# A change to a kernel

A Trainium2 kernel in raw Bass. Each change is traced through the code before it is run; then its result is given, and at the end why.

## The inputs

From the reference program:

~~~python
kernel_name = 'mk_vit_tower_d2_tok_img1024_r4_66972a'
~~~

The reference program's inputs, by name, type and shape:

~~~text
x: float32 [64, 3, 96, 96]
L0_tok_cls_token: float32 [1, 1, 256]
L0_tok_cls_pos_embedding: float32 [1, 1, 256]
L0_tok_ln1_g: float32 [768]
L0_tok_ln1_b: float32 [768]
L0_tok_W: float32 [768, 256]
L0_tok_bias: float32 [256]
L0_tok_ln2_g: float32 [256]
L0_tok_ln2_b: float32 [256]
L0_attn_wq: float32 [256, 256]
L0_attn_bq: float32 [256]
L0_attn_wk: float32 [256, 256]
L0_attn_bk: float32 [256]
L0_attn_wv: float32 [256, 256]
L0_attn_bv: float32 [256]
L0_attn_wp: float32 [256, 256]
L0_attn_bp: float32 [256]
L0_ffn_w1: float32 [1024, 256]
L0_ffn_conv_w: float32 [1024, 1, 3]
L0_ffn_conv_b: float32 [1024]
L0_ffn_w2: float32 [256, 1024]
L1_attn_Wq: float32 [256, 256]
L1_attn_bq: float32 [256]
L1_attn_Wk: float32 [256, 256]
L1_attn_bk: float32 [256]
L1_attn_Wv: float32 [256, 256]
L1_attn_bv: float32 [256]
L1_attn_Wo: float32 [256, 256]
L1_attn_bo: float32 [256]
L1_attn_rel_bias: float32 [257, 16]
L1_ffn_Wr: float32 [256, 16]
L1_ffn_br: float32 [16]
L1_ffn_W1: float32 [16, 256, 512]
L1_ffn_b1: float32 [16, 512]
L1_ffn_W2: float32 [16, 512, 256]
L1_ffn_b2: float32 [16, 256]
~~~

## The kernel

This version passes the check below. Parts that the changes do not touch are left out, as marked.

~~~python
from contextlib import ExitStack
import numpy as np
import concourse.bass as bass
from concourse import mybir
F32 = mybir.dt.float32
BF16 = mybir.dt.bfloat16
U32 = mybir.dt.uint32
I32 = mybir.dt.int32
ALU = mybir.AluOpType
ACT = mybir.ActivationFunctionType
AX = mybir.AxisListType
P = 128
B, C, IMG, PATCH = 64, 3, 96, 16
HP = IMG // PATCH
NP = HP * HP
T = NP + 1
D = 256
FP = C * PATCH * PATCH
KF = FP // P
H, DH = 16, 16
QH = 64 // DH
FH = 1024
MH = FH // P
E, EH = 16, 512
EPS = 1e-5
MAGIC = 1.5 * 2.0 ** 23
NI = 8
NB = B // NI
CTX = 2
ITERS = NB // CTX
NT = NI * T
J = 3
R = (NT + J - 1) // J
NTP = J * R
NPB = NI * NP
RP = NPB // J
NPAIR = NI // 2
HT = H * T
GH = 3
G = 6
GK = GH * T
PR = 64 + T
Y0 = 2 * PR
DV = DH + 1
COLS = NB * J
PAIRS = 2 * B * T
TILES = (PAIRS + E * (P - 1)) // P
SLOTS = TILES * P
NROWS = SLOTS + P
class Bag:
    pass
def phase(nc, fn, *args):
    with ExitStack() as c:
        used = []
        def sem(name):
            used.append(c.enter_context(nc.semaphore(name)))
            return used[-1]
        fn(nc, c, sem, *args)
        numbers = sorted(s.num for s in used)
        with nc.Block() as block:
            @block.gpsimd
            def _(g):
                start = 0
                for i in range(1, len(numbers) + 1):
                    if i == len(numbers) or numbers[i] != numbers[i - 1] + 1:
                        g.sem_clear(range(numbers[start], numbers[i - 1] + 1))
                        start = i
def group_col(g):
    return GK * g if g < G - 1 else HT - GK
def build(nc, d, out):
    h0 = nc.dram_tensor("tokens_d", (B * T + P, D), F32, kind="Internal").ap()
    base_d = nc.dram_tensor("base_d", (COLS, R, D), F32, kind="Internal").ap()
    xs_d = nc.dram_tensor("xs_d", (NROWS, D), F32, kind="Internal").ap()
    os_d = nc.dram_tensor("os_d", (NROWS, D), F32, kind="Internal").ap()
    b1_d = nc.dram_tensor("b1_d", (3, E * EH), BF16, kind="Internal").ap()
    b2_d = nc.dram_tensor("b2_d", (3, E * D), BF16, kind="Internal").ap()
    with ExitStack() as ctx:
        def sb(name, shape, dt=F32):
            return ctx.enter_context(nc.sbuf_tensor(name, shape, dt))
        k = Bag()
        k.ident = sb("ident", [P, P])
        k.ident_bf = sb("ident_bf", [P, P], BF16)
        k.ones = sb("ones", [P, P])
        k.xn = sb("xn", [R, COLS, D])
        k.logits = sb("logits", [R, COLS, E])
        k.ps = ctx.enter_context(nc.psum_tensor("ps", [P, 8, 512], F32))
        with ExitStack() as tower_ctx:
            def sbt(name, shape, dt=F32):
                return tower_ctx.enter_context(nc.sbuf_tensor(name, shape, dt))
            k.half = sbt("half", [P, J])
            k.attn = []
            for l in range(2):
                a = Bag()
                a.w = sbt(f"attn_w{l}", [P, 4, 2, D])
                a.qb, a.kb, a.vb = (sbt(f"attn_{n}b{l}", [P, 2]) for n in "qkv")
                a.ob = sbt(f"attn_ob{l}", [P, D])
                a.bias = sbt(f"score_bias{l}", [P, HT])
                k.attn.append(a)
            k.rot = sbt("rot", [P, P])
            k.cos, k.sin = sbt("cos", [P, T]), sbt("sin", [P, T])
            k.head_mask = sbt("head_mask", [P, QH])
            k.value_mask = sbt("value_mask", [GK, H])
            k.w1 = sbt("w1", [P, 2, FH], BF16)
            k.w2 = sbt("w2", [P, MH, D], BF16)
            k.wunit = sbt("wunit", [P, 2])
            k.conv = sbt("conv", [P, MH, 4])
            k.wr = sbt("wr", [P, 2, E])
            k.br = sbt("br", [P, E])
            phase(nc, setup_embed, d, k, h0, xs_d, os_d, b1_d, b2_d)
            phase(nc, tower, k, h0, base_d)
        phase(nc, experts, d, k, base_d, xs_d, os_d, b1_d, b2_d, out)
def setup_embed(nc, ctx, sem, d, k, h0, xs_d, os_d, b1_d, b2_d):
    def sb(name, shape, dt=F32):
        return ctx.enter_context(nc.sbuf_tensor(name, shape, dt))
    wp = sb("wp", [P, KF, D])
# ... lines 116 to 119 left out
    out_bias = sb("out_bias", [RP, D])
    g2, b2, pos = sb("g2", [RP, D]), sb("b2", [RP, D]), sb("pos", [RP, J, D])
    cls, cls_pos = sb("cls", [B, D]), sb("cls_pos", [B, D])
    zero = sb("zero", [P, D])
    rel_rev = sb("rel_rev", [P, H, T])
    wt = [sb("w1_raw", [P, 2 * FH]), sb("w2_raw", [P, MH * D])]
    wq = [sb("w1_round", [P, 2 * FH]), sb("w2_round", [P, MH * D])]
    wsum, wscale = sb("wsum", [P, 2]), sb("wscale", [P, 2])
    eb = [sb("eb1", [E, EH]), sb("eb2", [E, D])]
    ebr = [sb("eb1_rest", [E, EH]), sb("eb2_rest", [E, D])]
    ebp = [[sb(f"eb{n + 1}_part{i}", [E, (EH, D)[n]], BF16) for i in range(3)] for n in range(2)]
    loads = [
        (k.ident[:, :], d.ident), (wp[:, :, :], d.W.rearrange("(k p) n -> p k n", p=P)),
        (g1[:, :], d.ln1_g), (b1[:, :], d.ln1_b), (bias_row[:, :], d.tok_bias.unsqueeze(0)),
        (g2[:, :], d.ln2_g.unsqueeze(0).broadcast_to([RP, D])), (b2[:, :], d.ln2_b.unsqueeze(0).broadcast_to([RP, D])),
        (pos[:, :, :], d.pos), (cls[:, :], d.cls.unsqueeze(0).broadcast_to([B, D])),
# ... lines 136 to 149 left out
    loaded, rel_loaded, filled = sem("loaded"), sem("rel_loaded"), sem("filled")
# ... lines 151 to 156 left out
    with nc.Block() as block:
        @block.sync
        def _(sp):
            for dst, src in loads:
                sp.dma_start(dst, src).then_inc(loaded, 16)
            sp.wait_ge(rel_clear, 1)
            rel = bass.AP(d.relT.tensor, 128 - (T - 1), [[1, T], [2 * 128 + 1, H], [1, T]])
            for o in (0, 64):
                sp.dma_start(rel_rev[o:o + T, :, :], rel).then_inc(rel_loaded, 16)
            sp.wait_ge(const_set, 5)
            sp.dma_start(h0[B * T:B * T + P, :], zero[:, :]).then_inc(filled, 16)
            sp.dma_start(xs_d.rearrange("(a p) n -> p a n", p=P),
                         zero[:, :].unsqueeze(1).broadcast_to([P, NROWS // P, D])).then_inc(filled, 16)
            sp.dma_start(os_d[SLOTS:NROWS, :], zero[:, :]).then_inc(filled, 16)
            sp.wait_ge(cls_done, 1)
            sp.dma_start(h0[0:B * T, :].rearrange("(b t) n -> b t n", t=T)[:, 0, :], cls[:, :]).then_inc(filled, 16)
            for n, dst in enumerate((b1_d, b2_d)):
                for i in range(3):
                    sp.wait_ge(split, 5 * n + (1, 3, 5)[i])
                    sp.dma_start(dst[i, :].rearrange("(e n) -> e n", e=E), ebp[n][i][:, :]).then_inc(split_out, 16)
            sp.wait_ge(filled, 16 * 4)
            sp.wait_ge(split_out, 16 * 6)
        @block.gpsimd
        def _(g):
            g.memset(rel_rev[:, :, :], 0.0).then_inc(rel_clear, 1)
            g.memset(k.ones[:, :], 1.0).then_inc(const_set, 1)
            g.memset(mean_w[:, :], 1.0 / FP).then_inc(const_set, 1)
            g.memset(zero[:, :], 0.0).then_inc(const_set, 1)
            g.memset(k.half[:, :], -0.5).then_inc(const_set, 1)
            g.wait_ge(rel_loaded, 32)
            rr = rel_rev[:, :, :]
            back = bass.AP(rr.tensor, T - 1, [list(rr.ap[0]), [T, H], [-1, T]])
            g.tensor_copy(k.attn[1].bias[:, :].rearrange("p (h t) -> p h t", h=H), back).then_inc(rel_done, 1)
        @block.vector
        def _(v):
            v.wait_ge(loaded, 16 * len(loads))
            v.tensor_copy(k.ident_bf[:, :], k.ident[:, :]).then_inc(const_set, 1)
            for i in range(KF):
                v.tensor_scalar(wc[:, i, 0:D], wp[:, i, :], g1[:, i:i + 1], None, ALU.mult).then_inc(gained, 1)
            v.memset(wc[:, :, D:D + 1], 1.0).then_inc(gained, 1)
            v.tensor_add(cls[:, :], cls[:, :], cls_pos[:, :]).then_inc(cls_done, 1)
            v.tensor_tensor(pos[:, :, :], pos[:, :, :], b2[:, :].unsqueeze(1).broadcast_to([RP, J, D]), ALU.add)\
                .then_inc(pos_done, 1)
            for n in range(2):
                v.tensor_reduce(wsum[:, n:n + 1], wt[n][:, :], AX.X, ALU.add, apply_absolute_value=True)\
                    .then_inc(wsum_done, 1)
            v.wait_ge(mean_mm, 1)
            v.tensor_tensor(wc[:, :, 0:D], wc[:, :, 0:D], k.ps[:, 0, 0:D].unsqueeze(1).broadcast_to([P, KF, D]),
                            ALU.subtract).then_inc(centred, 1)
            v.wait_ge(bias_mm, 1)
            v.tensor_copy(out_bias[:, :], k.ps[0:RP, 1, 0:D]).then_inc(centred, 1)
            v.wait_ge(wsum_mm, 1)
            v.tensor_scalar(wsum[:, :], k.ps[:, 2, 0:2], 1.0 / (D * FH), 1e-5, ALU.mult, ALU.max).then_inc(wq_step, 1)
            v.wait_ge(wq_step, 1)
            v.reciprocal(wscale[:, :], wsum[:, :]).then_inc(wq_step, 1)
            v.wait_ge(wq_step, 2)
            v.reciprocal(k.wunit[:, :], wscale[:, :]).then_inc(wq_step, 1)
            for n, dst in enumerate((k.w1[:, :, :], k.w2[:, :, :])):
                v.tensor_scalar(wq[n][:, :], wt[n][:, :], wscale[:, n:n + 1], MAGIC, ALU.mult, ALU.add)\
                    .then_inc(wq_step, 1)
                v.wait_ge(wq_step, 4 + 3 * n)
                v.tensor_scalar(wq[n][:, :], wq[n][:, :], MAGIC, -1.0, ALU.subtract, ALU.max).then_inc(wq_step, 1)
                v.wait_ge(wq_step, 5 + 3 * n)
                v.tensor_scalar(dst.rearrange("p k n -> p (k n)"), wq[n][:, :], 1.0, None, ALU.min)\
                    .then_inc(wq_step, 1)
            for n in range(2):
                v.tensor_copy(ebp[n][0][:, :], eb[n][:, :]).then_inc(split, 1)
                v.wait_ge(split, 5 * n + 1)
                v.tensor_tensor(ebr[n][:, :], eb[n][:, :], ebp[n][0][:, :], ALU.subtract).then_inc(split, 1)
                v.wait_ge(split, 5 * n + 2)
                v.tensor_copy(ebp[n][1][:, :], ebr[n][:, :]).then_inc(split, 1)
                v.wait_ge(split, 5 * n + 3)
                v.tensor_tensor(ebr[n][:, :], ebr[n][:, :], ebp[n][1][:, :], ALU.subtract).then_inc(split, 1)
                v.wait_ge(split, 5 * n + 4)
                v.tensor_copy(ebp[n][2][:, :], ebr[n][:, :]).then_inc(split, 1)
        @block.scalar
        def _(a):
            a.wait_ge(loaded, 16 * len(loads))
            for l in range(2):
                a.mul(k.attn[l].qb[:, :], k.attn[l].qb[:, :], DH ** -0.5).then_inc(q_scaled, 1)
        @block.tensor
        def _(t):
            t.wait_ge(const_set, 5)
            t.wait_ge(loaded, 16 * len(loads))
            t.wait_ge(gained, KF)
            for i in range(KF):
                mm = t.matmul(k.ps[:, 0, 0:D], mean_w[:, :], wc[:, i, 0:D], start=(i == 0), stop=(i == KF - 1))
            mm.then_inc(mean_mm, 1)
            for i in range(KF):
                t.matmul(k.ps[0:RP, 1, 0:D], b1[:, i:i + 1].broadcast_to([P, RP]), wp[:, i, :],
                         start=(i == 0), stop=False)
            t.matmul(k.ps[0:RP, 1, 0:D], k.ones[0:1, 0:RP], bias_row[:, :], start=False, stop=True)\
                .then_inc(bias_mm, 1)
            t.wait_ge(wsum_done, 2)
            t.matmul(k.ps[:, 2, 0:2], k.ones[:, :], wsum[:, :], start=True, stop=True).then_inc(wsum_mm, 1)
    cs = []
# ... lines 253 to 262 left out
        c.norm, c.powers, c.stored = sem(f"e_norm{s}"), sem(f"e_powers{s}"), sem(f"stored{s}")
        c.z_done, c.tok_done = sem(f"z_done{s}"), sem(f"tok_done{s}")
        cs.append(c)
    ps = k.ps
    NORM = 9
    PIECES = 10
# ... lines 269 to 276 left out
        def _(sp):
            def load(c, it):
                sp.dma_start(c.x[:, :, :], d.x[:, bass.ds(it * (CTX * NPB) + c.s * NPB, NPB)]
                             .rearrange("(k p) n -> p k n", p=P)).then_inc(c.x_loaded, 16)
            for c in cs:
                load(c, 0)
            def body(it, last):
                for c in cs:
                    if not last:
                        sp.wait_ge(c.prod_mm, it + 1)
                        load(c, it + 1)
                for c in cs:
                    sp.wait_ge(c.tok_done, it + 1)
                    for j in range(J):
                        for row, n, img, s in pieces(j):
                            sp.dma_start(h0[bass.ds(it * (CTX * NI * T) + ((c.s * NI + img) * T + 1 + s), n), :],
                                         c.tok[row:row + n, j, :]).then_inc(c.stored, 16)
            with sp.Fori(0, ITERS - 1) as it:
                body(it, False)
            body(ITERS - 1, True)
            for c in cs:
                sp.wait_ge(c.stored, 16 * PIECES * ITERS)
        @block.scalar
        def _(a):
            with a.Fori(0, ITERS) as it:
                for c in cs:
                    a.wait_ge(c.x_loaded, it * 16 + 16)
                    for i in range(KF):
                        a.activation(c.xx[:, i, :], c.x[:, i, :], ACT.Square).then_inc(c.squared, 1)
        @block.tensor
        def _(t):
            def body(it, first):
                for c in cs:
                    t.wait_ge(c.x_loaded, it * 16 + 16)
                    if not first:
                        t.wait_ge(c.z_done, it)
                    for j in range(J):
                        for i in range(KF):
                            t.matmul(ps[0:RP, 4 * c.s + j, 0:D + 1], c.x[:, i, RP * j:RP * j + RP], wc[:, i, :],
                                     start=(i == 0), stop=(i == KF - 1))
                    t.wait_ge(c.squared, it * KF + KF)
                    for j in range(J):
                        for i in range(KF):
                            mm = t.matmul(ps[0:RP, 4 * c.s + 3, j:j + 1], c.xx[:, i, RP * j:RP * j + RP],
                                          k.ones[:, 0:1], start=(i == 0), stop=(i == KF - 1))
                    mm.then_inc(c.prod_mm, 1)
            body(0, True)
            with t.Fori(1, ITERS) as it:
                body(it, False)
        @block.gpsimd
        def _(g):
            def body(it, first):
                for c in cs:
                    g.wait_ge(c.norm, it * NORM + 4)
                    g.tensor_tensor(c.rstd[:, :], c.var[:, :], k.half[0:RP, :], ALU.pow).then_inc(c.powers, 1)
                for c in cs:
                    g.wait_ge(c.norm, it * NORM + 7)
                    g.tensor_tensor(c.rstd[:, :], c.var[:, :], k.half[0:RP, :], ALU.pow).then_inc(c.powers, 1)
                for c in cs:
                    g.wait_ge(c.norm, it * NORM + 9)
                    if not first:
                        g.wait_ge(c.stored, it * (16 * PIECES))
                    g.tensor_tensor(c.tok[:, :, :], c.z[:, :, :], pos[:, :, :], ALU.add).then_inc(c.tok_done, 1)
            body(0, True)
            with g.Fori(1, ITERS) as it:
                body(it, False)
# ... lines 343 to 390 left out
def tower(nc, ctx, sem, k, h0, base_d):
    def sb(name, shape, dt=F32):
        return ctx.enter_context(nc.sbuf_tensor("t_" + name, shape, dt))
    SIGNALS = dict(
# ... lines 395 to 407 left out
    cs = []
    for s in range(CTX):
        c = Bag()
        c.s, c.sem = s, {n: sem(f"{n}_{s}") for n in SIGNALS}
        c.ps = k.ps[:, 4 * s:4 * s + 4, :]
        c.h, c.hb, c.xh, c.qf = (sb(f"{n}{s}", [R, J, D]) for n in ("h", "hb", "xh", "qf"))
# ... lines 414 to 417 left out
        c.xt = sb(f"xt{s}", [P, 2, NTP])
# ... lines 419 to 452 left out
    def wait(eng, c, it, name, n):
        eng.wait_ge(c.sem[name], it * SIGNALS[name] + n)
# ... lines 455 to 457 left out
    LENGTH = dict(project0=30.0, attend0=38.0, ffn=50.0, project1=26.0, attend1=40.0)
    STAGES = tuple(LENGTH)
# ... lines 460 to 476 left out
        first, last = STAGES[0], STAGES[-1]
        together(stages(cs[0], [(n, 0) for n in STAGES]),
                 stages(cs[1], [(n, 0) for n in STAGES[:-1]], LENGTH[first]))
# ... lines 480 to 483 left out
    PAIR_SPAN = NPAIR + 2.5
    def sync_program(sp):
        def load(c, it):
            row = it * (CTX * NT) + c.s * NT
            sp.dma_start(c.h_in[:, :, :], h0[bass.ds(row, NTP), :].rearrange("(j p) n -> p j n", p=R))\
                .then_inc(c.sem["h_loaded"], 16)
# ... lines 490 to 494 left out
        def body(it, first, last):
            for c in cs:
                if c is b and not first:
                    store(b, it - 1)
                if not last:
                    wait(sp, c, it, "h_bias", 1)
                    load(c, it + 1)
            store(a, it)
# ... lines 503 to 724 left out
    def gpsimd_program(g):
        def power(c, it, n):
            wait(g, c, it, "ln", 4 * n + 3)
            g.tensor_tensor(c.rstd[:, :], c.var[:, :], k.half[0:R, :], ALU.pow).then_inc(c.sem["ln_power"], 1)
# ... lines 729 to 744 left out
        def stage(name, c, it):
# ... lines 746 to 761 left out
            if l == 1:
                yield (NPAIR + 1.8) / PAIR_SPAN
                power(c, it, 3)
                yield 1.0
                wait(g, c, it, "ln", 16)
                g.tensor_copy(k.xn[:, bass.ds(it * (CTX * J) + c.s * J, J), :], c.xh[:, :, :])\
                    .then_inc(c.sem["xn_kept"], 1)
                wait(g, c, it, "logit", 1)
                wait(g, c, it, "xn_kept", 1)
                g.tensor_tensor(c.base[:, :, :], c.h[:, :, :], c.xh[:, :, :], ALU.add).then_inc(c.sem["base"], 1)
        run(g, stage)
    def scalar_program(a):
        def evacuate_x(c, it, n):
            wait(a, c, it, "xt_mm", max(n, 1))
            a.activation(c.xt[:, :, :], c.ps[:, 0:2, 0:NTP], ACT.Copy).then_inc(c.sem["xt"], 1)
        def queries_keys(c, it, l):
            w = k.attn[l]
# ... lines 779 to 854 left out
    def tensor_program(t):
# ... lines 856 to 1009 left out
        def stage(name, c, it):
# ... lines 1011 to 1038 left out
            if l == 1:
                yield (NPAIR + 2.1) / PAIR_SPAN
                transpose_x(c, it, 3)
                yield (NPAIR + 2.3) / PAIR_SPAN
                wait(t, c, it, "xt", 3)
                for j in range(J):
                    for f in range(2):
# ... lines 1046 to 1052 left out
        block.gpsimd(gpsimd_program)
        block.scalar(scalar_program)
        block.tensor(tensor_program)
def experts(nc, ctx, sem, d, k, base_d, xs_d, os_d, b1_d, b2_d, out):
    def sb(name, shape, dt=F32):
        return ctx.enter_context(nc.sbuf_tensor(name, shape, dt))
    ew1 = sb("ew1", [P, E, 2, EH])
    ew2 = sb("ew2", [P, E, EH // P, D])
    eb1, eb2 = sb("eb1_rows", [3, E, EH], BF16), sb("eb2_rows", [3, E, D], BF16)
    ones_bf = sb("ones_bf", [P, P], BF16)
    w1, w2 = sb("weight1", [R, COLS]), sb("weight2", [R, COLS])
    dest = [sb("dest1", [R, COLS], U32), sb("dest2", [R, COLS], U32)]
    tile_expert = sb("tile_expert", [1, TILES], I32)
    ew_loaded, eb_loaded = sem("ew_loaded"), sem("eb_loaded")
    scattered = [sem("scattered1"), sem("scattered2")]
    ps = k.ps
    with ExitStack() as dctx:
        def sbd(name, shape, dt=F32):
            return dctx.enter_context(nc.sbuf_tensor(name, shape, dt))
        big = [R, COLS, E]
        pr, pr2, ta, tb = (sbd(n, big) for n in ("probs", "probs_rest", "tmp_a", "tmp_b"))
        oh = [sbd("choice1", big), sbd("choice2", big)]
        both = sbd("both", big, BF16)
# ... lines 1076 to 1078 left out
        rank, upto, valid, spare, tile_no = (sbd("rank", [R, E]), sbd("upto", [R, R]), sbd("valid", [R, COLS]),
                                             sbd("spare", [R, 2, COLS]), sbd("tile_no", [1, TILES]))
        upto_bf = sbd("upto_bf", [R, R], BF16)
        t_loaded, step, expo, counted, dests = sem("t_loaded"), sem("step"), sem("expo"), sem("counted"), sem("dests")
        experts_known = sem("experts_known")
        tables = [(rank[:, :], d.rank), (upto[:, :], d.upto), (valid[:, :], d.valid), (spare[:, :, :], d.spare),
                  (tile_no[:, :], d.tile_no)]
        with nc.Block() as block:
            @block.sync
            def _(sp):
                for dst, src in tables:
                    sp.dma_start(dst, src).then_inc(t_loaded, 16)
                for n, (dst, src) in enumerate(((eb1, b1_d), (eb2, b2_d))):
                    sp.dma_start(dst[:, :, :].rearrange("i e n -> i (e n)"), src).then_inc(eb_loaded, 16)
                for e in range(E):
                    sp.dma_start(ew1[:, e, :, :], d.W1[e].rearrange("(k p) n -> p k n", p=P)).then_inc(ew_loaded, 16)
                for e in range(E):
                    sp.dma_start(ew2[:, e, :, :], d.W2[e].rearrange("(k p) n -> p k n", p=P)).then_inc(ew_loaded, 16)
            @block.scalar
            def _(a):
                a.wait_ge(step, 2)
                a.activation(pr[:, :, :], pr[:, :, :], ACT.Exp).then_inc(expo, 1)
            @block.tensor
            def _(t):
                t.wait_ge(t_loaded, 16 * len(tables))
                t.wait_ge(counted, 1)
                flat = both[:, :, :].rearrange("p c e -> p (c e)")
                t.matmul(ps[0:R, 0, 0:COLS * E], upto_bf[:, :], flat, start=True, stop=True).then_inc(counted, 1)
                t.matmul(ps[0:R, 1, 0:COLS * E], ones_bf[0:R, 0:R], flat, start=True, stop=True).then_inc(counted, 1)
            @block.vector
            def _(v):
# ... lines 1110 to 1179 left out
                for n in range(2):
                    did(v.tensor_tensor(dst[:, :, :], src[:, :, :], oh[n][:, :, :], ALU.mult))
                    did(v.tensor_reduce(red[:, :], dst[:, :, :], AX.X, ALU.add))
                    v.tensor_tensor(dest[n][:, :], red[:, :], spare[:, n, :], ALU.add).then_inc(dests, 1)
                    v.wait_ge(dests, n + 1)
            @block.gpsimd
            def _(g):
                for n in range(2):
                    g.wait_ge(dests, n + 1)
                    for i in range(COLS):
                        g.indirect_dma_start(xs_d, bass.IndirectOffsetOnAxis(ap=dest[n][:, i:i + 1], axis=0),
                                             k.xn[:, i, :], None).then_inc(scattered[n], 16)
                for n in range(2):
                    g.wait_ge(scattered[n], 16 * COLS)
    cs = []
    for s in range(2):
        c = Bag()
        c.s = s
        c.x, c.xt = sb(f"mx{s}", [P, D]), sb(f"mxt{s}", [P, 2, P])
        c.h, c.ht, c.o = sb(f"mh{s}", [P, EH]), sb(f"mht{s}", [P, EH]), sb(f"mo{s}", [P, D])
        c.x_in, c.x_turned, c.xt_ready = sem(f"x_in{s}"), sem(f"x_turned{s}"), sem(f"xt_ready{s}")
        c.h_mm, c.gelu, c.h_turned, c.ht_ready = sem(f"h_mm{s}"), sem(f"gelu{s}"), sem(f"h_turned{s}"), sem(f"ht_ready{s}")
        c.o_mm, c.o_ready, c.o_out = sem(f"o_mm{s}"), sem(f"o_ready{s}"), sem(f"o_out{s}")
        c.ps = ps[:, 4 * s:4 * s + 4, :]
        cs.append(c)
    N = TILES // 2
    with nc.Block() as block:
        @block.sync
        def _(sp):
            def load(c, it):
                sp.dma_start(c.x[:, :], xs_d[bass.ds(it * (2 * P) + c.s * P, P), :]).then_inc(c.x_in, 16)
            for c in cs:
                load(c, 0)
            def body(it, last):
                for c in cs:
                    if not last:
                        sp.wait_ge(c.x_turned, it + 1)
                        load(c, it + 1)
                for c in cs:
                    sp.wait_ge(c.o_ready, it + 1)
                    sp.dma_start(os_d[bass.ds(it * (2 * P) + c.s * P, P), :], c.o[:, :]).then_inc(c.o_out, 16)
            with sp.Fori(0, N - 1) as it:
                body(it, False)
            body(N - 1, True)
            for c in cs:
                sp.wait_ge(c.o_out, 16 * N)
        @block.tensor
        def _(t):
            t.wait_ge(ew_loaded, 16 * 2 * E)
            t.wait_ge(eb_loaded, 32)
            def body(it, first):
                experts_of = []
                for c in cs:
                    t.wait_ge(c.x_in, it * 16 + 16)
                    for f in range(2):
                        tr = t.transpose(c.ps[:, 0, P * f:P * f + P], c.x[:, P * f:P * f + P], k.ident[:, :])
                    tr.then_inc(c.x_turned, 1)
                for c in cs:
                    e = t.value_load(tile_expert[0:1, bass.ds(it * 2 + c.s, 1)], min_val=0, max_val=E - 1)
                    experts_of.append(e)
                    t.matmul(c.ps[:, 1, :], ones_bf[0:3, :], eb1[:, bass.ds(e, 1), :].rearrange("i o n -> i (o n)"),
                             start=True, stop=False)
                    t.wait_ge(c.xt_ready, it + 1)
                    for f in range(2):
                        mm = t.matmul(c.ps[:, 1, :], c.xt[:, f, :],
                                      ew1[:, bass.ds(e, 1), f, :].rearrange("p o n -> p (o n)"),
                                      start=False, stop=(f == 1))
                    mm.then_inc(c.h_mm, 1)
                for c in cs:
                    t.wait_ge(c.gelu, it + 1)
                    for f in range(4):
                        tr = t.transpose(c.ps[:, 2, P * f:P * f + P], c.h[:, P * f:P * f + P], k.ident[:, :])
                    tr.then_inc(c.h_turned, 1)
                for c, e in zip(cs, experts_of):
                    if not first:
                        t.wait_ge(c.o_ready, it)
                    t.matmul(c.ps[:, 3, 0:D], ones_bf[0:3, :], eb2[:, bass.ds(e, 1), :].rearrange("i o n -> i (o n)"),
                             start=True, stop=False)
                    t.wait_ge(c.ht_ready, it + 1)
                    for f in range(4):
                        mm = t.matmul(c.ps[:, 3, 0:D], c.ht[:, P * f:P * f + P],
                                      ew2[:, bass.ds(e, 1), f, :].rearrange("p o n -> p (o n)"),
                                      start=False, stop=(f == 3))
                    mm.then_inc(c.o_mm, 1)
            body(0, True)
            with t.Fori(1, N) as it:
                body(it, False)
        @block.scalar
        def _(a):
            with a.Fori(0, N) as it:
                for c in cs:
                    a.wait_ge(c.h_mm, it + 1)
                    a.activation(c.h[:, :], c.ps[:, 1, :], ACT.Gelu).then_inc(c.gelu, 1)
        @block.vector
        def _(v):
            def body(it, first):
                for c in cs:
                    v.wait_ge(c.x_turned, it + 1)
                    v.tensor_copy(c.xt[:, :, :].rearrange("p f n -> p (f n)"), c.ps[:, 0, 0:2 * P]).then_inc(c.xt_ready, 1)
                for c in cs:
                    v.wait_ge(c.h_turned, it + 1)
                    v.tensor_copy(c.ht[:, :], c.ps[:, 2, :]).then_inc(c.ht_ready, 1)
                for c in cs:
                    v.wait_ge(c.o_mm, it + 1)
                    if not first:
                        v.wait_ge(c.o_out, it * 16)
                    v.tensor_copy(c.o[:, :], c.ps[:, 3, 0:D]).then_inc(c.o_ready, 1)
            body(0, True)
            with v.Fori(1, N) as it:
                body(it, False)
    NBUF = 6
    ob = [[ew1[0:R, i, n, 0:D] for i in range(NBUF)] for n in range(2)]
    res = [ew1[0:R, i, 0, D:2 * D] for i in range(NBUF)]
    got = [sem(f"got{i}") for i in range(NBUF)]
    based = [sem(f"based{i}") for i in range(NBUF)]
    first_add, summed = sem("first_add"), sem("summed")
    stored = [sem(f"final{i}") for i in range(NBUF)]
    out_rows = out.rearrange("b t n -> (b t) n")
    with nc.Block() as block:
        @block.gpsimd
        def _(g):
            for i in range(COLS):
                b = i % NBUF
                if i >= NBUF:
                    g.wait_ge(summed, i - NBUF + 1)
                for n in range(2):
                    g.indirect_dma_start(ob[n][b], None, os_d,
                                         bass.IndirectOffsetOnAxis(ap=dest[n][:, i:i + 1], axis=0)).then_inc(got[b], 16)
        @block.sync
        def _(sp):
            for i in range(COLS):
                b = i % NBUF
                if i >= NBUF:
                    sp.wait_ge(stored[b], 16 * (i // NBUF))
                sp.dma_start(res[b], base_d[i]).then_inc(based[b], 16)
        @block.vector
        def _(v):
            for i in range(COLS):
                b = i % NBUF
                v.wait_ge(based[b], 16 * (i // NBUF + 1))
                v.wait_ge(got[b], 32 * (i // NBUF + 1))
                v.scalar_tensor_tensor(res[b], ob[0][b], w1[:, i:i + 1], res[b], ALU.mult, ALU.add)\
                    .then_inc(first_add, 1)
                v.wait_ge(first_add, i + 1)
                v.scalar_tensor_tensor(res[b], ob[1][b], w2[:, i:i + 1], res[b], ALU.mult, ALU.add)\
                    .then_inc(summed, 1)
        @block.scalar
        def _(a):
            for i in range(COLS):
                b = i % NBUF
                rows = R if i % J < J - 1 else NT - (J - 1) * R
                start = NT * (i // J) + R * (i % J)
                a.wait_ge(summed, i + 1)
                a.dma_start(out_rows[start:start + rows, :], res[b][0:rows, :]).then_inc(stored[b], 16)
            for b in range(NBUF):
                a.wait_ge(stored[b], 16 * len(range(b, COLS, NBUF)))
def shape_constants():
    f = np.float32
    t = {}
# ... lines 1339 to 1371 left out
    for n in range(2):
        spare[:, n, :] = (1.0 - valid) * (SLOTS + n * COLS + np.arange(COLS))
    t["spare"] = spare
    t["tile_no"] = np.arange(TILES, dtype=f)[None]
    return t
def kernel(**inputs):
    import concourse.bacc as bacc
    from concourse.bass_utils import run_bass_kernel_spmd
    a = {n: np.asarray(v) for n, v in inputs.items()}
    nc = bacc.Bacc("TRN2", target_bir_lowering=False, num_devices=1)
    arrays = {}
    def give(name, array):
        array = np.ascontiguousarray(array)
        name = "in_" + name
        arrays[name] = array
        return nc.dram_tensor(name, array.shape, mybir.dt.from_np(array.dtype), kind="ExternalInput").ap()
    def columns(v, n):
        return v.reshape(n, P).T
    d, t = Bag(), shape_constants()
    d.ident, d.pos, d.cos, d.sin, d.rot = (give(n, t[n]) for n in ("ident", "pos", "cos", "sin", "rot"))
    d.head_mask, d.value_mask, d.causal = (give(n, t[n]) for n in ("head_mask", "value_mask", "causal"))
    d.rank, d.upto, d.valid, d.spare, d.tile_no = (give(n, t[n]) for n in ("rank", "upto", "valid", "spare", "tile_no"))
    x = a["x"].reshape(B, C, HP, PATCH, HP, PATCH)
    d.x = give("x", x.transpose(3, 5, 1, 0, 2, 4).reshape(FP, B * NP))
    d.cls, d.cls_pos = give("cls", a["L0_tok_cls_token"].reshape(D)), give("cls_pos", a["L0_tok_cls_pos_embedding"].reshape(D))
    d.ln1_g, d.ln1_b = give("ln1_g", columns(a["L0_tok_ln1_g"], KF)), give("ln1_b", columns(a["L0_tok_ln1_b"], KF))
    d.W, d.tok_bias = give("W", a["L0_tok_W"]), give("tok_bias", a["L0_tok_bias"])
    d.ln2_g, d.ln2_b = give("ln2_g", a["L0_tok_ln2_g"]), give("ln2_b", a["L0_tok_ln2_b"])
    d.attn_w = [[give(f"L0_{n}", a[f"L0_attn_{n}"].T) for n in ("wq", "wk", "wv", "wp")],
                [give(f"L1_{n}", a[f"L1_attn_{n}"]) for n in ("Wq", "Wk", "Wv", "Wo")]]
    d.attn_b = [[give(f"L{l}_b{n}", columns(a[f"L{l}_attn_b{n}"], 2)) for n in "qkv"] for l in range(2)]
    d.attn_ob = [give("L0_bp", a["L0_attn_bp"]), give("L1_bo", a["L1_attn_bo"])]
    d.w1T, d.w2T = give("w1T", a["L0_ffn_w1"].T), give("w2T", a["L0_ffn_w2"].T)
    conv = np.concatenate((a["L0_ffn_conv_w"].reshape(FH, 3), a["L0_ffn_conv_b"].reshape(FH, 1)), axis=1)
    d.conv = give("conv", conv.reshape(MH, P, 4).transpose(1, 0, 2))
    d.relT = give("relT", a["L1_attn_rel_bias"].T)
    d.Wr, d.br = give("Wr", a["L1_ffn_Wr"]), give("br", a["L1_ffn_br"])
    d.W1, d.b1, d.W2, d.b2 = (give(n, a[f"L1_ffn_{n}"]) for n in ("W1", "b1", "W2", "b2"))
    out = nc.dram_tensor("out", (B, T, D), F32, kind="ExternalOutput").ap()
    build(nc, d, out)
    r = run_bass_kernel_spmd(nc, [arrays], core_ids=[0])
    return r.results[0]["out"]
~~~

## The check

Each version is built for the chip and then run in the instruction-level simulator with its race detector on. The run must end, and the outputs must be finite and agree with the reference within bounds. A version can fail by a data race, a semaphore race, a deadlock, NaN or inf, wrong values, a read of memory that it has not written, or a refusal by the build. The simulator fills memory that was never written with NaN and refuses most reads of bytes that still belong to an earlier tile. The race detector takes semaphore waits and drains, with what follows from them, as order. Queue order serves between TensorE's matmuls and transposes, except in the row-tile case below; on another engine it does not order a compute instruction's write after an earlier compute instruction's read, whatever the distance. It also counts as data races, when nothing orders them, two engines on one PSUM bank and 32-partition quadrant, reads included; two matmuls from different row tiles of one tiling mode into one bank and quadrant; and two Pool instructions in which different Q7 cores both read or both write the same 16 partitions, the cores being counted from each operand's start partition. A wait on an engine's compute instruction covers its earlier compute instructions. Most reads of SBUF or PSUM bytes last written under another tensor's name are refused, padding included.

## Change 1, to the kernel above

~~~diff
--- before.py
+++ after.py
@@ -47,6 +47,7 @@
 TILES = (PAIRS + E * (P - 1)) // P
 SLOTS = TILES * P
 NROWS = SLOTS + P
+XW = D + 2
 class Bag:
     pass
 def phase(nc, fn, *args):
@@ -70,8 +71,8 @@
 def build(nc, d, out):
     h0 = nc.dram_tensor("tokens_d", (B * T + P, D), F32, kind="Internal").ap()
     base_d = nc.dram_tensor("base_d", (COLS, R, D), F32, kind="Internal").ap()
-    xs_d = nc.dram_tensor("xs_d", (NROWS, D), F32, kind="Internal").ap()
-    os_d = nc.dram_tensor("os_d", (NROWS, D), F32, kind="Internal").ap()
+    xs_d = nc.dram_tensor("xs_d", (NROWS, XW), F32, kind="Internal").ap()
+    weighted_d = nc.dram_tensor("weighted_d", (2 * COLS * R + 2 * P, D), F32, kind="Internal").ap()
     b1_d = nc.dram_tensor("b1_d", (3, E * EH), BF16, kind="Internal").ap()
     b2_d = nc.dram_tensor("b2_d", (3, E * D), BF16, kind="Internal").ap()
     with ExitStack() as ctx:
@@ -81,7 +82,7 @@
         k.ident = sb("ident", [P, P])
         k.ident_bf = sb("ident_bf", [P, P], BF16)
         k.ones = sb("ones", [P, P])
-        k.xn = sb("xn", [R, COLS, D])
+        k.xn = sb("xn", [R, COLS, XW])
         k.logits = sb("logits", [R, COLS, E])
         k.ps = ctx.enter_context(nc.psum_tensor("ps", [P, 8, 512], F32))
         with ExitStack() as tower_ctx:
@@ -106,10 +107,10 @@
             k.conv = sbt("conv", [P, MH, 4])
             k.wr = sbt("wr", [P, 2, E])
             k.br = sbt("br", [P, E])
-            phase(nc, setup_embed, d, k, h0, xs_d, os_d, b1_d, b2_d)
+            phase(nc, setup_embed, d, k, h0, xs_d, weighted_d, b1_d, b2_d)
             phase(nc, tower, k, h0, base_d)
-        phase(nc, experts, d, k, base_d, xs_d, os_d, b1_d, b2_d, out)
-def setup_embed(nc, ctx, sem, d, k, h0, xs_d, os_d, b1_d, b2_d):
+        phase(nc, experts, d, k, base_d, xs_d, weighted_d, b1_d, b2_d, out)
+def setup_embed(nc, ctx, sem, d, k, h0, xs_d, weighted_d, b1_d, b2_d):
     def sb(name, shape, dt=F32):
         return ctx.enter_context(nc.sbuf_tensor(name, shape, dt))
     wp = sb("wp", [P, KF, D])
@@ -120,7 +121,7 @@
     out_bias = sb("out_bias", [RP, D])
     g2, b2, pos = sb("g2", [RP, D]), sb("b2", [RP, D]), sb("pos", [RP, J, D])
     cls, cls_pos = sb("cls", [B, D]), sb("cls_pos", [B, D])
-    zero = sb("zero", [P, D])
+    zero, filler = sb("zero", [P, D]), sb("filler", [P, 2, XW])
     rel_rev = sb("rel_rev", [P, H, T])
     wt = [sb("w1_raw", [P, 2 * FH]), sb("w2_raw", [P, MH * D])]
     wq = [sb("w1_round", [P, 2 * FH]), sb("w2_round", [P, MH * D])]
@@ -129,7 +130,7 @@
     ebr = [sb("eb1_rest", [E, EH]), sb("eb2_rest", [E, D])]
     ebp = [[sb(f"eb{n + 1}_part{i}", [E, (EH, D)[n]], BF16) for i in range(3)] for n in range(2)]
     loads = [
-        (k.ident[:, :], d.ident), (wp[:, :, :], d.W.rearrange("(k p) n -> p k n", p=P)),
+        (k.ident[:, :], d.ident), (filler[:, :, :], d.filler), (wp[:, :, :], d.W.rearrange("(k p) n -> p k n", p=P)),
         (g1[:, :], d.ln1_g), (b1[:, :], d.ln1_b), (bias_row[:, :], d.tok_bias.unsqueeze(0)),
         (g2[:, :], d.ln2_g.unsqueeze(0).broadcast_to([RP, D])), (b2[:, :], d.ln2_b.unsqueeze(0).broadcast_to([RP, D])),
         (pos[:, :, :], d.pos), (cls[:, :], d.cls.unsqueeze(0).broadcast_to([B, D])),
@@ -163,18 +164,22 @@
             rel = bass.AP(d.relT.tensor, 128 - (T - 1), [[1, T], [2 * 128 + 1, H], [1, T]])
             for o in (0, 64):
                 sp.dma_start(rel_rev[o:o + T, :, :], rel).then_inc(rel_loaded, 16)
+            sp.wait_ge(loaded, 16 * len(loads))
             sp.wait_ge(const_set, 5)
             sp.dma_start(h0[B * T:B * T + P, :], zero[:, :]).then_inc(filled, 16)
-            sp.dma_start(xs_d.rearrange("(a p) n -> p a n", p=P),
-                         zero[:, :].unsqueeze(1).broadcast_to([P, NROWS // P, D])).then_inc(filled, 16)
-            sp.dma_start(os_d[SLOTS:NROWS, :], zero[:, :]).then_inc(filled, 16)
+            for s in range(2):
+                sp.dma_start(xs_d[0:SLOTS, :].rearrange("(a s p) n -> p s a n", s=2, p=P)[:, s, :, :],
+                             filler[:, s:s + 1, :].broadcast_to([P, TILES // 2, XW])).then_inc(filled, 16)
+            sp.dma_start(xs_d[SLOTS:NROWS, :], filler[:, 0, :]).then_inc(filled, 16)
+            sp.dma_start(weighted_d[0:2 * COLS * R, :].rearrange("(a b) n -> a b n", b=J * R)[:, J * R - 1, :],
+                         zero[0:2 * NB, :]).then_inc(filled, 16)
             sp.wait_ge(cls_done, 1)
             sp.dma_start(h0[0:B * T, :].rearrange("(b t) n -> b t n", t=T)[:, 0, :], cls[:, :]).then_inc(filled, 16)
             for n, dst in enumerate((b1_d, b2_d)):
                 for i in range(3):
                     sp.wait_ge(split, 5 * n + (1, 3, 5)[i])
                     sp.dma_start(dst[i, :].rearrange("(e n) -> e n", e=E), ebp[n][i][:, :]).then_inc(split_out, 16)
-            sp.wait_ge(filled, 16 * 4)
+            sp.wait_ge(filled, 16 * 6)
             sp.wait_ge(split_out, 16 * 6)
         @block.gpsimd
         def _(g):
@@ -764,7 +769,7 @@
                 power(c, it, 3)
                 yield 1.0
                 wait(g, c, it, "ln", 16)
-                g.tensor_copy(k.xn[:, bass.ds(it * (CTX * J) + c.s * J, J), :], c.xh[:, :, :])\
+                g.tensor_copy(k.xn[:, bass.ds(it * (CTX * J) + c.s * J, J), 0:D], c.xh[:, :, :])\
                     .then_inc(c.sem["xn_kept"], 1)
                 wait(g, c, it, "logit", 1)
                 wait(g, c, it, "xn_kept", 1)
@@ -1053,22 +1058,23 @@
         block.gpsimd(gpsimd_program)
         block.scalar(scalar_program)
         block.tensor(tensor_program)
-def experts(nc, ctx, sem, d, k, base_d, xs_d, os_d, b1_d, b2_d, out):
+def experts(nc, ctx, sem, d, k, base_d, xs_d, weighted_d, b1_d, b2_d, out):
     def sb(name, shape, dt=F32):
         return ctx.enter_context(nc.sbuf_tensor(name, shape, dt))
     ew1 = sb("ew1", [P, E, 2, EH])
     ew2 = sb("ew2", [P, E, EH // P, D])
     eb1, eb2 = sb("eb1_rows", [3, E, EH], BF16), sb("eb2_rows", [3, E, D], BF16)
     ones_bf = sb("ones_bf", [P, P], BF16)
-    w1, w2 = sb("weight1", [R, COLS]), sb("weight2", [R, COLS])
-    dest = [sb("dest1", [R, COLS], U32), sb("dest2", [R, COLS], U32)]
     tile_expert = sb("tile_expert", [1, TILES], I32)
     ew_loaded, eb_loaded = sem("ew_loaded"), sem("eb_loaded")
-    scattered = [sem("scattered1"), sem("scattered2")]
     ps = k.ps
     with ExitStack() as dctx:
         def sbd(name, shape, dt=F32):
             return dctx.enter_context(nc.sbuf_tensor(name, shape, dt))
+        w1, w2 = sbd("weight1", [R, COLS]), sbd("weight2", [R, COLS])
+        dest = [sbd("dest1", [R, COLS], U32), sbd("dest2", [R, COLS], U32)]
+        row_ids = sbd("row_ids", [R, 2, COLS])
+        scattered, tagged = [sem("scattered1"), sem("scattered2")], sem("rows_tagged")
         big = [R, COLS, E]
         pr, pr2, ta, tb = (sbd(n, big) for n in ("probs", "probs_rest", "tmp_a", "tmp_b"))
         oh = [sbd("choice1", big), sbd("choice2", big)]
@@ -1082,7 +1088,7 @@
         t_loaded, step, expo, counted, dests = sem("t_loaded"), sem("step"), sem("expo"), sem("counted"), sem("dests")
         experts_known = sem("experts_known")
         tables = [(rank[:, :], d.rank), (upto[:, :], d.upto), (valid[:, :], d.valid), (spare[:, :, :], d.spare),
-                  (tile_no[:, :], d.tile_no)]
+                  (tile_no[:, :], d.tile_no), (row_ids[:, :, :], d.row_ids)]
         with nc.Block() as block:
             @block.sync
             def _(sp):
@@ -1184,24 +1190,31 @@
                     v.wait_ge(dests, n + 1)
             @block.gpsimd
             def _(g):
-                for n in range(2):
+                g.wait_ge(t_loaded, 16 * len(tables))
+                for n, w in enumerate((w1, w2)):
                     g.wait_ge(dests, n + 1)
+                    if n == 1:
+                        g.wait_ge(scattered[0], 16 * COLS)
+                    g.tensor_copy(k.xn[:, :, D:D + 1], row_ids[:, n, :].unsqueeze(2)).then_inc(tagged, 1)
+                    g.tensor_copy(k.xn[:, :, D + 1:XW], w[:, :].unsqueeze(2)).then_inc(tagged, 1)
+                    g.wait_ge(tagged, 2 * n + 2)
                     for i in range(COLS):
                         g.indirect_dma_start(xs_d, bass.IndirectOffsetOnAxis(ap=dest[n][:, i:i + 1], axis=0),
                                              k.xn[:, i, :], None).then_inc(scattered[n], 16)
-                for n in range(2):
-                    g.wait_ge(scattered[n], 16 * COLS)
+                g.wait_ge(scattered[1], 16 * COLS)
     cs = []
     for s in range(2):
         c = Bag()
         c.s = s
-        c.x, c.xt = sb(f"mx{s}", [P, D]), sb(f"mxt{s}", [P, 2, P])
+        c.x, c.xt = sb(f"mx{s}", [P, XW]), sb(f"mxt{s}", [P, 2, P])
         c.h, c.ht, c.o = sb(f"mh{s}", [P, EH]), sb(f"mht{s}", [P, EH]), sb(f"mo{s}", [P, D])
+        c.to, c.weight = sb(f"result_row{s}", [P, 1], U32), sb(f"pair_weight{s}", [P, 1])
         c.x_in, c.x_turned, c.xt_ready = sem(f"x_in{s}"), sem(f"x_turned{s}"), sem(f"xt_ready{s}")
         c.h_mm, c.gelu, c.h_turned, c.ht_ready = sem(f"h_mm{s}"), sem(f"gelu{s}"), sem(f"h_turned{s}"), sem(f"ht_ready{s}")
-        c.o_mm, c.o_ready, c.o_out = sem(f"o_mm{s}"), sem(f"o_ready{s}"), sem(f"o_out{s}")
+        c.o_mm, c.o_ready, c.o_out, c.tags = sem(f"o_mm{s}"), sem(f"o_ready{s}"), sem(f"o_out{s}"), sem(f"tags{s}")
         c.ps = ps[:, 4 * s:4 * s + 4, :]
         cs.append(c)
+    base_in = sem("base_in")
     N = TILES // 2
     with nc.Block() as block:
         @block.sync
@@ -1210,30 +1223,47 @@
                 sp.dma_start(c.x[:, :], xs_d[bass.ds(it * (2 * P) + c.s * P, P), :]).then_inc(c.x_in, 16)
             for c in cs:
                 load(c, 0)
-            def body(it, last):
-                for c in cs:
-                    if not last:
-                        sp.wait_ge(c.x_turned, it + 1)
-                        load(c, it + 1)
-                for c in cs:
-                    sp.wait_ge(c.o_ready, it + 1)
-                    sp.dma_start(os_d[bass.ds(it * (2 * P) + c.s * P, P), :], c.o[:, :]).then_inc(c.o_out, 16)
-            with sp.Fori(0, N - 1) as it:
+            sp.dma_start(k.xn[:, :, 0:D], base_d.rearrange("c r n -> r c n")).then_inc(base_in, 16)
+            with sp.Fori(1, N) as it:
+                for c in cs:
+                    sp.wait_ge(c.x_turned, it)
+                    sp.nop(nofuse=True)
+                    sp.wait_ge(c.tags, it * 2)
+                    sp.nop(nofuse=True)
+                    load(c, it)
+            sp.wait_ge(base_in, 16)
+        @block.gpsimd
+        def _(g):
+            def body(it, first):
+                for c in cs:
+                    g.wait_ge(c.x_in, it * 16 + 16)
+                    if not first:
+                        g.wait_ge(c.o_out, it * 16)
+                    g.nop(nofuse=True)
+                    g.tensor_copy(c.to[:, :], c.x[:, D:D + 1]).then_inc(c.tags, 1)
+                    g.tensor_copy(c.weight[:, :], c.x[:, D + 1:XW]).then_inc(c.tags, 1)
+                for c in cs:
+                    g.wait_ge(c.tags, it * 2 + 2)
+                    g.wait_ge(c.o_ready, it + 1)
+                    g.nop(nofuse=True)
+                    g.indirect_dma_start(weighted_d, bass.IndirectOffsetOnAxis(ap=c.to[:, 0:1], axis=0),
+                                         c.o[:, :], None).then_inc(c.o_out, 16)
+            body(0, True)
+            with g.Fori(1, N) as it:
                 body(it, False)
-            body(N - 1, True)
             for c in cs:
-                sp.wait_ge(c.o_out, 16 * N)
+                g.wait_ge(c.o_out, 16 * N)
         @block.tensor
         def _(t):
             t.wait_ge(ew_loaded, 16 * 2 * E)
             t.wait_ge(eb_loaded, 32)
-            def body(it, first):
+            def turn_x(c, it):
+                t.wait_ge(c.x_in, it * 16 + 16)
+                for f in range(2):
+                    tr = t.transpose(c.ps[:, 0, P * f:P * f + P], c.x[:, P * f:P * f + P], k.ident[:, :])
+                tr.then_inc(c.x_turned, 1)
+            def body(it, first, last):
                 experts_of = []
-                for c in cs:
-                    t.wait_ge(c.x_in, it * 16 + 16)
-                    for f in range(2):
-                        tr = t.transpose(c.ps[:, 0, P * f:P * f + P], c.x[:, P * f:P * f + P], k.ident[:, :])
-                    tr.then_inc(c.x_turned, 1)
                 for c in cs:
                     e = t.value_load(tile_expert[0:1, bass.ds(it * 2 + c.s, 1)], min_val=0, max_val=E - 1)
                     experts_of.append(e)
@@ -1246,6 +1276,8 @@
                                       start=False, stop=(f == 1))
                     mm.then_inc(c.h_mm, 1)
                 for c in cs:
+                    if not last:
+                        turn_x(c, it + 1)
                     t.wait_ge(c.gelu, it + 1)
                     for f in range(4):
                         tr = t.transpose(c.ps[:, 2, P * f:P * f + P], c.h[:, P * f:P * f + P], k.ident[:, :])
@@ -1261,9 +1293,12 @@
                                       ew2[:, bass.ds(e, 1), f, :].rearrange("p o n -> p (o n)"),
                                       start=False, stop=(f == 3))
                     mm.then_inc(c.o_mm, 1)
-            body(0, True)
-            with t.Fori(1, N) as it:
-                body(it, False)
+            for c in cs:
+                turn_x(c, 0)
+            body(0, True, False)
+            with t.Fori(1, N - 1) as it:
+                body(it, False, False)
+            body(N - 1, False, True)
         @block.scalar
         def _(a):
             with a.Fori(0, N) as it:
@@ -1272,67 +1307,67 @@
                     a.activation(c.h[:, :], c.ps[:, 1, :], ACT.Gelu).then_inc(c.gelu, 1)
         @block.vector
         def _(v):
-            def body(it, first):
-                for c in cs:
-                    v.wait_ge(c.x_turned, it + 1)
-                    v.tensor_copy(c.xt[:, :, :].rearrange("p f n -> p (f n)"), c.ps[:, 0, 0:2 * P]).then_inc(c.xt_ready, 1)
-                for c in cs:
+            def turned_x(c, it, first):
+                v.wait_ge(c.x_turned, it + 1)
+                if not first:
+                    v.wait_ge(c.h_mm, it)
+                v.tensor_copy(c.xt[:, :, :].rearrange("p f n -> p (f n)"), c.ps[:, 0, 0:2 * P]).then_inc(c.xt_ready, 1)
+            def body(it, first, last):
+                for c in cs:
+                    if not last:
+                        turned_x(c, it + 1, False)
                     v.wait_ge(c.h_turned, it + 1)
                     v.tensor_copy(c.ht[:, :], c.ps[:, 2, :]).then_inc(c.ht_ready, 1)
                 for c in cs:
-                    v.wait_ge(c.o_mm, it + 1)
+                    v.wait_ge(c.tags, it * 2 + 2)
                     if not first:
                         v.wait_ge(c.o_out, it * 16)
-                    v.tensor_copy(c.o[:, :], c.ps[:, 3, 0:D]).then_inc(c.o_ready, 1)
-            body(0, True)
-            with v.Fori(1, N) as it:
-                body(it, False)
-    NBUF = 6
-    ob = [[ew1[0:R, i, n, 0:D] for i in range(NBUF)] for n in range(2)]
-    res = [ew1[0:R, i, 0, D:2 * D] for i in range(NBUF)]
-    got = [sem(f"got{i}") for i in range(NBUF)]
-    based = [sem(f"based{i}") for i in range(NBUF)]
-    first_add, summed = sem("first_add"), sem("summed")
-    stored = [sem(f"final{i}") for i in range(NBUF)]
+                    v.wait_ge(c.o_mm, it + 1)
+                    v.tensor_scalar(c.o[:, :], c.ps[:, 3, 0:D], c.weight[:, :], None, ALU.mult).then_inc(c.o_ready, 1)
+            for c in cs:
+                turned_x(c, 0, True)
+            body(0, True, False)
+            with v.Fori(1, N - 1) as it:
+                body(it, False, False)
+            body(N - 1, False, True)
+    taken = ew1[0:R, :, :, :].rearrange("p e f n -> p (e f n)")
+    got = [[taken[:, (2 * b + n) * J * D:(2 * b + n + 1) * J * D] for n in range(2)] for b in range(NB)]
+    got_in = [sem(f"got_in{b}") for b in range(NB)]
+    added, stored = sem("added"), sem("out_stored")
     out_rows = out.rearrange("b t n -> (b t) n")
+    last_rows = NT - (J - 1) * R
     with nc.Block() as block:
-        @block.gpsimd
-        def _(g):
-            for i in range(COLS):
-                b = i % NBUF
-                if i >= NBUF:
-                    g.wait_ge(summed, i - NBUF + 1)
-                for n in range(2):
-                    g.indirect_dma_start(ob[n][b], None, os_d,
-                                         bass.IndirectOffsetOnAxis(ap=dest[n][:, i:i + 1], axis=0)).then_inc(got[b], 16)
+        def load(eng, b, n):
+            rows = (n * COLS + J * b) * R
+            eng.dma_start(got[b][n].rearrange("p (j n) -> p j n", j=J),
+                          weighted_d[rows:rows + J * R, :].rearrange("(j p) n -> p j n", p=R)).then_inc(got_in[b], 16)
         @block.sync
         def _(sp):
-            for i in range(COLS):
-                b = i % NBUF
-                if i >= NBUF:
-                    sp.wait_ge(stored[b], 16 * (i // NBUF))
-                sp.dma_start(res[b], base_d[i]).then_inc(based[b], 16)
+            for b in range(NB):
+                load(sp, b, 0)
+            sp.wait_ge(stored, 16 * 2 * NB)
         @block.vector
         def _(v):
-            for i in range(COLS):
-                b = i % NBUF
-                v.wait_ge(based[b], 16 * (i // NBUF + 1))
-                v.wait_ge(got[b], 32 * (i // NBUF + 1))
-                v.scalar_tensor_tensor(res[b], ob[0][b], w1[:, i:i + 1], res[b], ALU.mult, ALU.add)\
-                    .then_inc(first_add, 1)
-                v.wait_ge(first_add, i + 1)
-                v.scalar_tensor_tensor(res[b], ob[1][b], w2[:, i:i + 1], res[b], ALU.mult, ALU.add)\
-                    .then_inc(summed, 1)
+            for b in range(NB):
+                sums = k.xn[:, J * b:J * b + J, 0:D]
+                v.wait_ge(got_in[b], 32)
+                for n in range(2):
+                    v.tensor_tensor(sums, got[b][n].rearrange("p (j n) -> p j n", j=J), sums, ALU.add)\
+                        .then_inc(added, 1)
+                    if n == 0:
+                        v.wait_ge(added, 2 * b + 1)
         @block.scalar
         def _(a):
-            for i in range(COLS):
-                b = i % NBUF
-                rows = R if i % J < J - 1 else NT - (J - 1) * R
-                start = NT * (i // J) + R * (i % J)
-                a.wait_ge(summed, i + 1)
-                a.dma_start(out_rows[start:start + rows, :], res[b][0:rows, :]).then_inc(stored[b], 16)
-            for b in range(NBUF):
-                a.wait_ge(stored[b], 16 * len(range(b, COLS, NBUF)))
+            for b in range(NB):
+                load(a, b, 1)
+            for b in range(NB):
+                a.wait_ge(added, 2 * b + 2)
+                start = NT * b
+                a.dma_start(out_rows[start:start + (J - 1) * R, :].rearrange("(j p) n -> p j n", p=R),
+                            k.xn[:, J * b:J * b + J - 1, 0:D]).then_inc(stored, 16)
+                start += (J - 1) * R
+                a.dma_start(out_rows[start:start + last_rows, :], k.xn[0:last_rows, J * b + J - 1, 0:D])\
+                    .then_inc(stored, 16)
 def shape_constants():
     f = np.float32
     t = {}
@@ -1372,6 +1407,10 @@
     for n in range(2):
         spare[:, n, :] = (1.0 - valid) * (SLOTS + n * COLS + np.arange(COLS))
     t["spare"] = spare
+    t["row_ids"] = ((np.arange(2)[None, :, None] * COLS + np.arange(COLS)[None, None]) * R
+                    + np.arange(R)[:, None, None]).astype(f)
+    t["filler"] = np.zeros((P, 2, XW), f)
+    t["filler"][:, :, D] = 2 * COLS * R + np.arange(2)[None] * P + np.arange(P)[:, None]
     t["tile_no"] = np.arange(TILES, dtype=f)[None]
     return t
 def kernel(**inputs):
@@ -1391,6 +1430,7 @@
     d.ident, d.pos, d.cos, d.sin, d.rot = (give(n, t[n]) for n in ("ident", "pos", "cos", "sin", "rot"))
     d.head_mask, d.value_mask, d.causal = (give(n, t[n]) for n in ("head_mask", "value_mask", "causal"))
     d.rank, d.upto, d.valid, d.spare, d.tile_no = (give(n, t[n]) for n in ("rank", "upto", "valid", "spare", "tile_no"))
+    d.row_ids, d.filler = give("row_ids", t["row_ids"]), give("filler", t["filler"])
     x = a["x"].reshape(B, C, HP, PATCH, HP, PATCH)
     d.x = give("x", x.transpose(3, 5, 1, 0, 2, 4).reshape(FP, B * NP))
     d.cls, d.cls_pos = give("cls", a["L0_tok_cls_token"].reshape(D)), give("cls_pos", a["L0_tok_cls_pos_embedding"].reshape(D))
~~~

### Trace

1. Hunks in order.
- XW = 258. `xs_d` becomes 258 wide, `os_d` gives way to `weighted_d`, and `k.xn` becomes [99,24,258].
- Setup adds `filler` [128,2,258], one more load and a `loaded` wait on SP. It fills `xs_d` in three DMAs and zeroes some `weighted_d` rows. `filled` goes to 6.
- Tower writes only `k.xn[..., 0:D]`.
- Experts moves `w1`, `w2` and `dest` into the inner scope and adds `row_ids` and `tagged`. Pool writes two tag columns before each scatter.
- The expert loop adds `c.to`, `c.weight`, `c.tags` and `base_in`. Pool scatters results, PE turns x one trip ahead, and Vector scales by weight.
- The final block becomes plain loads into `ew1`, adds into `k.xn`, and stores.
- Host tables `row_ids` and `filler` are added.

2. Constants: T=37, NT=296, R=99, NTP=297, COLS=24, TILES=6768//128=52, SLOTS=6656, NROWS=6784, N=26. `weighted_d` has 4752+256=5008 rows.

3. Setup fills. `"(a s p) n -> p s a n"` over 6656 rows gives a=26, and `[:, s, :, :]` is [128,26,258], which matches the broadcast source. The tail is 128 rows from `filler[:, 0, :]`. The zero store picks row 296 in each block of 297; 4752/297=16=2*NB, matching `zero[0:16]`. Fills counted: h0, two xs, tail, weighted and cls make 6, as `16 * 6` says. `filler` is a member of `loads`, and `sp.wait_ge(loaded, 16 * len(loads))` comes before its reads. That wait cannot deadlock, since all the loads were issued earlier on SP. `const_set` 5 still comes from four Pool memsets and one Vector copy.

4. Are the tag columns written before the scatter reads them? `row_ids` is (99,2,24) on the host, and Pool waits for six tables. The writes of `w1`/`w2` and helper `did` are left out; the visible tail between them and `dests` holds no weight write, and a wait on `dests` covers earlier Vector instructions. Pool waits for `tagged` at 2 for n=0 and 4 for n=1. Both copies cover all 99 partitions and 24 columns, so every byte of `k.xn[:, i, :]` is defined. The n=1 rewrite of columns D and D+1 would race with the first scatters, but `g.wait_ge(scattered[0], 16 * COLS)` closes it. The two copies in a pair touch different columns from the same start partition, so each Q7 core stays on its own partitions.

5. Scope move. After `dctx`, the `mx`, `to` and other buffers may reuse bytes of `dest`, `w1` and `row_ids`. Pool waits for `scattered[1]` at the end and `scattered[0]` earlier, so offset reads are finished at the block's end. No later line uses `dest` or `w1`. New tensors are written before use: c.x by DMA over 258 columns, `to` and `weight` by Pool on 128 partitions.

6. Space in the expert loop, in bytes: ew1 65536, ew2 65536, eb1 16384, eb2 8192, ones_bf 256, tile_expert 208; outer k tensors 512+256+512+24768+1536=27584; two contexts at about 7184 each. The sum is about 198,064 against roughly 212,992 usable. The tower grows by 192 bytes, and its total cannot be formed.

7. c.x reuse. SP at it=1 waits x_turned 1 and tags 2, then loads tile pair 1; at it=25 it waits 25 and 50. Both readers, PE transposes and both Pool copies, are done. x_in reaches 16*26 over loads 0..25, matching `it * 16 + 16`.

8. PE one trip ahead. In body(0), the h matmuls wait xt_ready 1, so Vector has read bank 0 before `turn_x(c, 1)` rewrites it. Vector's `turned_x(c, 1)` waits x_turned 2 and h_mm 1, so the old `c.xt` has been consumed. In body(12), turn_x(13) follows xt_ready 13, and Vector waits x_turned 14 and h_mm 13. Body(25) skips the turn, and both engines have counts 26. Bank 1 is rewritten after gelu, bank 2 after ht_ready, and bank 3 after `t.wait_ge(c.o_ready, it)`. `c.h` is rewritten only after a later h_mm, which follows the h transposes on PE. `c.ht` is rewritten after h_turned, which is later in PE order than the previous o matmuls.

9. Could the ring deadlock? PE in body(it) waits x_in for it+1. That load needs tags 2(it+1), which need x_in for it and o_out 16·it. The latter needs scatter it-1, hence o_ready it, produced at the end of Vector body(it-1). Vector there needs turned_x(it), whose PE transpose was in body(it-1), o_mm it from PE body(it-1), and tags 2·it from the preceding Pool trip. All are from earlier positions. In body(0), Pool tags need only x_in 16, SP loads trip 1, and PE proceeds. Context 1 follows the same order: its turn comes after context 0's h transposes, which need only gelu. No cycle exists.

10. c.to, c.weight and c.o. Pool trip it+1 writes tags only after o_out 16(it+1). That implies the scatter ended, and its issue implied o_ready it+1, so Vector had read the weight. Vector writes `c.o` after o_out it*16. The scatter waits tags and o_ready. Increments of each compute semaphore come from one engine, and the waits ask for complete trips. The Vector instruction has one PSUM tensor input and an SBUF [P,1] scalar, both legal, and writes SBUF. Pool touches SBUF only; ids up to 5007 are exact in fp32 and in the cast.

11. Scatter destinations. The Trainium skill's DMA page says that a repeated row within one indirect DMA keeps only one writer. Real ids are unique; empty slots use 4752+128s+p, unique within a tile and different between contexts. The same context reuses them only after o_out. Since worst-case padding gives at most 52 tiles, every valid pair lies in a processed tile. Invalid rows go to 6656+n*24+i, at most 6703, which are never processed. Their destinations, rows 296 of each block, are the zeroed ones. Thus all 4752 rows read later are written.

12. `k.xn` receives `base_d` on SP in the expert block. Both scatters that read it have completed, and SP waits `base_in`. The shape [99,24,256] matches on both sides. The tower wrote base_d fully enough for the old full-column loads.

13. Final block. `got` uses 16*768=12288 of 16384 elements of `ew1`, whose matmul reads are over: the last o_out depends on o_mm. `got_in[b]` needs both loads at 32. Vector waits `added` 1 before its second add at b=0, and 15 at b=7. The ACT store waits 2, then up to 16. Stores cover 198+98=296 rows; total `stored` is 256, which SP awaits. Columns of different b are disjoint.

14. Values: base + w1·o1 + w2·o2 with the product rounded first; expert biases are inside o as before. Any difference is rounding only. The riskiest access is the early bank 0 rewrite by `turn_x`, closed by `t.wait_ge(c.xt_ready, it + 1)`; next is the `xn` tag rewrite, closed by the scattered[0] wait. No fault is found, so a pass is forecast, with residual doubt over hidden lines and overlapping scatters into one DRAM tensor.

Verdict before the run: it passes the check (chance of passing: 87 in 100).

### Result

The version passed the check.

## Why change 1 passed

A near version failed with a data race:

~~~text
RaceCondition: Single-core race (core 0)
WRITE(weighted_d) without proper synchronization with prior op WRITE(weighted_d) that updates o_out0 to 208, but this WRITE only waited on o_out0 >= 192 since its last clear or decrement (4 increments before that are not counted). Both are SDMA packets (numbered per (queue, engine) ring, over the whole run, in the order their producers registered them): prior is packet #72 on SWDGE queue 0 (qPoolDynamic) engine 12; current is packet #73 on SWDGE queue 0 (qPoolDynamic) engine 12: same ring (engine 12), but no packet from #72 up to (not including) #73 carries DMB or WB, and a bit on the later pa [cut]
[cut]
~~~

From that version to this one (the hunks that bear on the fault; 4 others are left out):

~~~diff
--- before.py
+++ after.py
@@ -73,5 +73,5 @@
     base_d = nc.dram_tensor("base_d", (COLS, R, D), F32, kind="Internal").ap()
     xs_d = nc.dram_tensor("xs_d", (NROWS, XW), F32, kind="Internal").ap()
-    weighted_d = nc.dram_tensor("weighted_d", (2 * COLS * R + P, D), F32, kind="Internal").ap()
+    weighted_d = nc.dram_tensor("weighted_d", (2 * COLS * R + 2 * P, D), F32, kind="Internal").ap()
     b1_d = nc.dram_tensor("b1_d", (3, E * EH), BF16, kind="Internal").ap()
     b2_d = nc.dram_tensor("b2_d", (3, E * D), BF16, kind="Internal").ap()
@@ -122,5 +122,5 @@
     g2, b2, pos = sb("g2", [RP, D]), sb("b2", [RP, D]), sb("pos", [RP, J, D])
     cls, cls_pos = sb("cls", [B, D]), sb("cls_pos", [B, D])
-    zero, filler = sb("zero", [P, D]), sb("filler", [P, XW])
+    zero, filler = sb("zero", [P, D]), sb("filler", [P, 2, XW])
     rel_rev = sb("rel_rev", [P, H, T])
     wt = [sb("w1_raw", [P, 2 * FH]), sb("w2_raw", [P, MH * D])]
@@ -168,6 +168,8 @@
             sp.wait_ge(const_set, 5)
             sp.dma_start(h0[B * T:B * T + P, :], zero[:, :]).then_inc(filled, 16)
-            sp.dma_start(xs_d.rearrange("(a p) n -> p a n", p=P),
-                         filler[:, :].unsqueeze(1).broadcast_to([P, NROWS // P, XW])).then_inc(filled, 16)
+            for s in range(2):
+                sp.dma_start(xs_d[0:SLOTS, :].rearrange("(a s p) n -> p s a n", s=2, p=P)[:, s, :, :],
+                             filler[:, s:s + 1, :].broadcast_to([P, TILES // 2, XW])).then_inc(filled, 16)
+            sp.dma_start(xs_d[SLOTS:NROWS, :], filler[:, 0, :]).then_inc(filled, 16)
             sp.dma_start(weighted_d[0:2 * COLS * R, :].rearrange("(a b) n -> a b n", b=J * R)[:, J * R - 1, :],
                          zero[0:2 * NB, :]).then_inc(filled, 16)
@@ -1410,6 +1410,6 @@
     t["row_ids"] = ((np.arange(2)[None, :, None] * COLS + np.arange(COLS)[None, None]) * R
                     + np.arange(R)[:, None, None]).astype(f)
-    t["filler"] = np.concatenate((np.zeros((P, D)), 2 * COLS * R + np.arange(P)[:, None], np.zeros((P, 1))),
-                                 axis=1).astype(f)
+    t["filler"] = np.zeros((P, 2, XW), f)
+    t["filler"][:, :, D] = 2 * COLS * R + np.arange(2)[None] * P + np.arange(P)[:, None]
     t["tile_no"] = np.arange(TILES, dtype=f)[None]
     return t
~~~

The place most easily broken is the result scatter into `weighted_d`. In one trip Pool issues context 0's scatter and then context 1's, and no wait on the first's `o_out` stands between them. They are safe only if their rows are disjoint.

Real pairs carry unique `row_ids`. Empty slots carry the filler id. Here `t["filler"][:, :, D]` adds `np.arange(2)[None] * P`, giving 4752 to 4879 for even tiles and 4880 to 5007 for odd ones. The `"(a s p) n -> p s a n"` fill puts each set in the tiles its context loads. Reuse within one context is ordered by `g.wait_ge(c.o_out, it * 16)`.

The near version had one set, `2 * COLS * R + np.arange(P)[:, None]`, for both contexts. Its message fits trip 12: the prior write brings `o_out0` to 208 = 16·13, while the later one had waited only for 192 = 16·12. That is very likely context 1's scatter of the same trip, though the message does not name the instructions. Both packets sit on one ring, and for these two writes the checker does not take ring order as completion. The Trainium skill's DMA page likewise says that two DMAs through one engine are not ordered.

The shared filler rows are never loaded at the end, so the near version's collision would probably leave the output unchanged on a chip (not run).

The trace in hindsight. The forecast was right. Step 11 decided it: filler ids `4752+128s+p` are "unique within a tile and different between contexts", and reuse waits for `o_out`. Step 6 recounts to 198,064 bytes. Step 4 rested partly on left-out writes of `w1` and `w2`, and step 12 on the left-out tower store of `base_d`. The result settles both for the simulator, along with step 14's doubts over hidden lines and over overlapping scatters into one DRAM tensor. It also settles the space in the tower and setup phases, whose totals could not be formed.

To carry over. When two indirect scatters to one DRAM tensor may be in flight together, list the rows that padding entries name as well as the real ones, and check that the two sets are disjoint or that a completion wait lies between the scatters.
